# A change to a kernel

A Trainium2 kernel in Tile for eight cores. Each change is traced through the code before it is run; then its result is given, and at the end why.

## The inputs

From the reference program:

~~~python
kernel_name = 'mk_macaron_d1_jaxref_r8_4f45bb'
~~~

The reference program's inputs, by name, type and shape, before any split over the cores:

~~~text
L0_attn_x: bfloat16 [8, 1024, 128]
L0_attn_time_decay: bfloat16 [128]
L0_attn_time_first: bfloat16 [128]
L0_attn_time_mix_k: bfloat16 [1, 1, 128]
L0_attn_time_mix_v: bfloat16 [1, 1, 128]
L0_attn_time_mix_r: bfloat16 [1, 1, 128]
L0_attn_Wk: bfloat16 [128, 128]
L0_attn_Wv: bfloat16 [128, 128]
L0_attn_Wr: bfloat16 [128, 128]
L0_attn_Wo: bfloat16 [128, 128]
L0_ffn_Wq: bfloat16 [128, 512]
L0_ffn_Wkv: bfloat16 [128, 1024]
L0_ffn_Ws: bfloat16 [128, 8]
L0_ffn_Wo: bfloat16 [8, 64, 128]
L0_ffn_bo: bfloat16 [8, 128]
~~~

## The kernel

This version passes the check below.

~~~python
from concourse import bass, mybir
F32 = mybir.dt.float32
BF = mybir.dt.bfloat16
ACT = mybir.ActivationFunctionType
ALU = mybir.AluOpType
LN_S = 5.545177444479562
def input_shard_spec():
    return {"L0_attn_x": (("core_a", "core_b", "hbm"), None, None)}
class K:
    def __init__(self, tc, ins, outs, pools):
        self.tc, self.nc, self.ins, self.outs = tc, tc.nc, ins, outs
        self.const, self.work, self.big, self.psS, self.psA, self.psO = pools
        self.uid = 0
    def aux(self, shape, dtype=F32):
        self.uid += 1
        return self.psA.tile(list(shape), dtype, name="aux%d" % self.uid, tag="aux")
    def tmp(self, shape, dtype, tag, bufs=2):
        self.uid += 1
        return self.work.tile(list(shape), dtype, name="%s_%d" % (tag, self.uid), tag=tag, bufs=bufs)
    def setup(self):
        nc, ins, const = self.nc, self.ins, self.const
        P, G = "L0_attn_", "L0_ffn_"
        nc.scalar.preload_act_table_set("natural_log_exp_and_others")
        self.x0 = const.tile([128, 4, 2, 128], BF, name="x0")
        xv = ins[P + "x"][0].rearrange("(w p b) c -> p w b c", w=4, b=2)
        nc.sync.dma_start(out=self.x0[:, 0:1], in_=xv[:, 0:1])
        self.wkv = const.tile([128, 1024], BF, name="wkv")
        self.wq = const.tile([128, 512], BF, name="wq")
        self.ws = const.tile([128, 8], BF, name="ws")
        nc.scalar.dma_start(out=self.wq[:], in_=ins[G + "Wq"][:, :])
        nc.sync.dma_start(out=self.x0[:, 1:4], in_=xv[:, 1:4])
        nc.scalar.dma_start(out=self.wkv[:], in_=ins[G + "Wkv"][:, :])
        nc.sync.dma_start(out=self.ws[:], in_=ins[G + "Ws"][:, :])
        self.ident = const.tile([128, 128], BF, name="ident")
        nc.gpsimd.memset(self.ident[:], 0.0)
        nc.gpsimd.affine_select(
            out=self.ident[:], in_=self.ident[:], compare_op=ALU.not_equal, fill=1.0, base=0,
            pattern=[[-1, 128]], channel_multiplier=1)
        self.epsb = const.tile([128, 1], F32, name="epsb")
        nc.gpsimd.memset(self.epsb[:], 1e-5)
        self.tie = const.tile([128, 8, 2], F32, name="tie")
        nc.gpsimd.iota(self.tie[:], pattern=[[-1, 8], [0, 2]], base=0, channel_multiplier=0,
                       allow_small_or_imprecise_dtypes=True)
        nc.gpsimd.tensor_scalar(out=self.tie[:], in0=self.tie[:], scalar1=2.0 ** -21, scalar2=0.0, op0=ALU.mult, op1=ALU.add)
        self.ltri = const.tile([128, 128], BF, name="ltri")
        nc.gpsimd.memset(self.ltri[:], 0.0)
        nc.gpsimd.affine_select(
            out=self.ltri[:], in_=self.ltri[:], compare_op=ALU.is_ge, fill=1.0, base=0,
            pattern=[[-1, 128]], channel_multiplier=1)
        self.ones = const.tile([128, 128], BF, name="ones")
        nc.gpsimd.memset(self.ones[:], 1.0)
        self.iota2 = const.tile([128, 128, 2], BF, name="iota2")
        nc.gpsimd.iota(self.iota2[:], pattern=[[1, 128], [0, 2]], base=0, channel_multiplier=0,
                       allow_small_or_imprecise_dtypes=True)
        self.iotap = const.tile([128, 1], F32, name="iotap")
        nc.gpsimd.iota(self.iotap[:], pattern=[[0, 1]], base=0, channel_multiplier=1,
                       allow_small_or_imprecise_dtypes=True)
        self.vaug = [self.big.tile([128, 8, 8, 65], BF, name="vaug%d" % f) for f in range(2)]
        for v in self.vaug:
            nc.gpsimd.memset(v[:, :, :, 64:65], 1.0)
        self.lnsb = const.tile([128, 1], F32, name="lnsb")
        nc.gpsimd.memset(self.lnsb[:], -LN_S)
        self.xnt2 = self.big.tile([128, 1025], BF, name="xnt2")
        nc.gpsimd.memset(self.xnt2[:, 0:1], 0.0)
        self.aa = self.big.tile([128, 1025], F32, name="aa")
        self.bb = self.big.tile([128, 1025], F32, name="bb")
        nc.gpsimd.memset(self.aa[:, 0:1], 0.0)
        nc.gpsimd.memset(self.bb[:, 0:1], 0.0)
    def setup_m(self):
        nc, const = self.nc, self.const
        wT = const.tile([128, 2, 4, 128], BF, name="wT")
        for a, w in enumerate((self.wq, self.wkv)):
            pt = self.aux((128, 4, 128), BF)
            for hp in range(4):
                nc.tensor.transpose(pt[:, hp, :], w[:, hp * 128:hp * 128 + 128], self.ident[:])
            (nc.scalar.copy if a else nc.vector.tensor_copy)(wT[:, a], pt[:])
        self.M = const.tile([128, 2, 4, 128], BF, name="M")
        pm = self.psS.tile([128, 2, 4, 128], F32, name="pm", tag="S")
        for hp in range(4):
            for hb in range(2):
                s = slice(64 * hb, 64 * hb + 64)
                nc.tensor.matmul(pm[:, hb, hp, :], lhsT=wT[s, 0, hp, :], rhs=wT[s, 1, hp, :], start=True, stop=True)
        nc.scalar.copy(self.M[:], pm[:])
    def setup_late(self):
        nc, ins, const = self.nc, self.ins, self.const
        P, G = "L0_attn_", "L0_ffn_"
        self.wof = const.tile([128, 4, 128], BF, name="wof")
        nc.sync.dma_start(out=self.wof[:], in_=ins[G + "Wo"].rearrange("(a b) d e -> (b d) a e", b=2))
        boB = const.tile([16, 128], BF, name="boB")
        nc.sync.dma_start(out=boB[:], in_=ins[G + "bo"][:, :].unsqueeze(1).to_broadcast([8, 2, 128]))
        self.boblk = const.tile([16, 2, 128], BF, name="boblk")
        m2 = const.tile([16, 8, 2], F32, name="m2")
        nc.gpsimd.memset(m2[:], 0.0)
        nc.gpsimd.affine_select(
            out=m2[:], in_=m2[:], compare_op=ALU.not_equal, fill=1.0, base=0,
            pattern=[[-2, 8], [-1, 2]], channel_multiplier=1)
        sel2 = const.tile([16, 2], F32, name="sel2")
        nc.vector.tensor_reduce(out=sel2[:], in_=m2[:].rearrange("p h i -> p i h"), axis=mybir.AxisListType.X, op=ALU.add)
        for i in range(2):
            nc.gpsimd.tensor_scalar(out=self.boblk[:, i, :], in0=boB[:], scalar1=sel2[:, i:i + 1], scalar2=0.0,
                                    op0=ALU.mult, op1=ALU.add)
        def col(name, ap):
            raw = const.tile([128, 1], BF, name=name + "_b")
            nc.sync.dma_start(out=raw[:], in_=ap)
            t = const.tile([128, 1], F32, name=name)
            nc.gpsimd.tensor_copy(t[:], raw[:])
            return t
        td = col("td", ins[P + "time_decay"].rearrange("(p o) -> p o", o=1))
        self.u = col("tf", ins[P + "time_first"].rearrange("(p o) -> p o", o=1))
        mix = {n: col("mix" + n, ins[P + "time_mix_" + n].rearrange("a b (p o) -> p (a b o)", o=1)) for n in "kvr"}
        self.ew = const.tile([128, 1], F32, name="ew")
        nc.scalar.activation(self.ew[:], td[:], ACT.Exp)
        nc.scalar.activation(self.ew[:], self.ew[:], ACT.Exp, scale=-1.0)
        self.eu = const.tile([128, 1], F32, name="eu")
        nc.scalar.activation(self.eu[:], self.u[:], ACT.Exp)
        self.A, self.B = {}, {}
        pt = self.aux((128, 4, 128), BF)
        for k, (n, nm) in enumerate((("k", "Wk"), ("v", "Wv"), ("r", "Wr"), ("o", "Wo"))):
            raw = const.tile([128, 128], BF, name="raw" + n)
            nc.sync.dma_start(out=raw[:], in_=ins[P + nm][:, :])
            nc.tensor.transpose(pt[:, k, :], raw[:], self.ident[:])
        wt = const.tile([128, 4, 128], BF, name="wt")
        nc.vector.tensor_copy(wt[:], pt[:])
        self.wot = wt[:, 3, :]
        for k, n in enumerate("kvr"):
            om = const.tile([128, 1], F32, name="om" + n)
            nc.gpsimd.tensor_scalar(out=om[:], in0=mix[n][:], scalar1=-1.0, scalar2=1.0, op0=ALU.mult, op1=ALU.add)
            for d, s in ((self.A, mix[n]), (self.B, om)):
                d[n] = const.tile([128, 128], BF, name="AB%s%d" % (n, d is self.A))
                nc.gpsimd.tensor_scalar(out=d[n][:], in0=wt[:, k, :], scalar1=s[:], scalar2=0.0, op0=ALU.mult, op1=ALU.add)
    def layernorm(self, X, xn, w0, w1, engines):
        nc = self.nc
        V = nc.vector
        n = 2 * (w1 - w0)
        st = self.tmp([128, n, 6], F32, "st%d" % n)
        for k in range(n):
            V.bn_stats(st[:, k, :], X[:, w0 + k // 2, k % 2, :])
        sm, df, qq, rs, nb = (self.tmp([128, n], F32, t + str(n)) for t in ("sm", "df", "qq", "rs", "nb"))
        V.tensor_tensor(out=df[:], in0=st[:, :, 1], in1=st[:, :, 4], op=ALU.subtract)
        V.tensor_tensor(out=qq[:], in0=st[:, :, 2], in1=st[:, :, 5], op=ALU.add)
        V.tensor_tensor(out=df[:], in0=df[:], in1=df[:], op=ALU.mult)
        V.scalar_tensor_tensor(out=qq[:], in0=df[:], scalar=32.0, in1=qq[:], op0=ALU.mult, op1=ALU.add)
        nc.scalar.activation(rs[:], qq[:], ACT.Ln, bias=self.epsb[:], scale=1.0 / 128)
        nc.scalar.activation(rs[:], rs[:], ACT.Exp, scale=-0.5)
        V.tensor_tensor(out=sm[:], in0=st[:, :, 1], in1=st[:, :, 4], op=ALU.add)
        V.scalar_tensor_tensor(out=nb[:], in0=sm[:], scalar=-0.5, in1=rs[:], op0=ALU.mult, op1=ALU.mult)
        for k in range(n):
            o, i = xn[:, w0 + k // 2, k % 2, :], X[:, w0 + k // 2, k % 2, :]
            e = engines[k % len(engines)]
            if e == "A":
                nc.scalar.activation(o, i, ACT.Identity, bias=nb[:, k:k + 1], scale=rs[:, k:k + 1])
            else:
                (nc.vector if e == "V" else nc.gpsimd).tensor_scalar(
                    out=o, in0=i, scalar1=rs[:, k:k + 1], scalar2=nb[:, k:k + 1], op0=ALU.mult, op1=ALU.add)
    def transposed(self, xn, w):
        pt = self.aux((128, 2, 128), BF)
        for b in range(2):
            self.nc.tensor.transpose(pt[:, b, :], xn[:, w, b, :], self.ident[:])
        return pt
    def ffn_alloc(self, f):
        big = self.big
        s = type("F", (), {})()
        s.f = f
        s.xn = big.tile([128, 4, 2, 128], BF, name="xn%d" % f)
        s.xnT = big.tile([128, 4, 2, 128], BF, name="xnT%d" % f)
        s.v = self.vaug[f]
        s.scr = [self.nc.dram_tensor("scr%d_%d" % (f, w), [32, 128], BF) for w in range(4)]
        s.wpt, s.posB, s.wB, s.sel, s.G, s.selT, s.O = {}, {}, {}, {}, {}, {}, {}
        return s
    def ffn_tokens(self, s, w, vact):
        nc = self.nc
        V = nc.vector
        pt = self.transposed(s.xn, w)
        V.tensor_copy(s.xnT[:, w], pt[:])
        pl = self.aux((128, 2, 8))
        for b in range(2):
            nc.tensor.matmul(pl[:, b, :], lhsT=s.xnT[:, w, b, :], rhs=self.ws[:], start=True, stop=True)
        l = self.tmp([128, 8, 2], F32, "l")
        V.tensor_tensor(out=l[:], in0=pl[:].rearrange("p i h -> p h i"), in1=self.tie[:], op=ALU.add)
        top = self.tmp([128, 2, 8], F32, "top")
        for b in range(2):
            V.max(top[:, b, :], l[:, :, b])
        mask = self.tmp([128, 8, 2], BF, "mask")
        V.tensor_tensor(out=mask[:], in0=l[:], in1=top[:, :, 2].unsqueeze(1).to_broadcast([128, 8, 2]), op=ALU.is_ge)
        sg = self.tmp([128, 8, 2], F32, "sg")
        nc.scalar.activation(sg[:], l[:], ACT.Exp, scale=-1.0)
        pp = self.aux((128, 8, 2))
        nc.tensor.matmul(pp[:], lhsT=self.ltri[:], rhs=mask[:].rearrange("p h i -> p (h i)"), start=True, stop=False)
        nc.tensor.matmul(pp[:, :, 1], lhsT=self.ones[:], rhs=mask[:, :, 0], start=False, stop=True)
        wp = self.tmp([128, 2, 8, 2], BF, "wp")
        off = self.tmp([128, 8, 2], F32, "off")
        nc.gpsimd.tensor_scalar(out=off[:], in0=mask[:], scalar1=-256.0, scalar2=256.0, op0=ALU.mult, op1=ALU.add)
        V.tensor_tensor(out=wp[:, 1], in0=pp[:], in1=off[:], op=ALU.add)
        s.sel[w] = self.tmp([128, 8, 128, 2], BF, "sel", 2)
        V.tensor_tensor(
            out=s.sel[w][:], in0=self.iota2[:].unsqueeze(1).to_broadcast([128, 8, 128, 2]),
            in1=wp[:, 1].unsqueeze(2).to_broadcast([128, 8, 128, 2]), op=ALU.is_equal)
        V.tensor_scalar(out=sg[:], in0=sg[:], scalar1=1.0, scalar2=None, op0=ALU.add)
        V.reciprocal(sg[:], sg[:])
        V.scalar_tensor_tensor(out=wp[:, 0], in0=sg[:], scalar=0.5, in1=mask[:], op0=ALU.mult, op1=ALU.mult)
        pwt = self.aux((32, 128), BF)
        nc.tensor.transpose(pwt[:], wp[:].rearrange("p a h b -> p (a h b)"), self.ident[:])
        wpt = s.wpt[w] = self.tmp([32, 128], BF, "wpt", 5)
        V.tensor_copy(wpt[:], pwt[:])
        scr = s.scr[w]
        nc.sync.dma_start(out=scr[:, :], in_=wpt[:])
        s.posB[w] = self.tmp([128, 8, 256], BF, "posB", 3)
        nc.sync.dma_start(
            out=s.posB[w][:], in_=scr[16:32, :].rearrange("(o h b) t -> o h (b t)", o=1, h=8).to_broadcast([128, 8, 256]))
        s.wB[w] = self.tmp([128, 4, 256], BF, "wB", 3)
        for hb in range(2):
            nc.sync.dma_start(
                out=s.wB[w][64 * hb:64 * hb + 64],
                in_=scr[0:16, :].rearrange("(o a c b) t -> o c a (b t)", o=1, c=2, b=2)[:, hb].to_broadcast([64, 4, 256]))
        for b in range(2):
            pv = self.aux((128, 8, 64))
            nc.tensor.matmul(pv[:].rearrange("p h d -> p (h d)"), lhsT=s.xnT[:, w, b, :], rhs=self.wkv[:, 512:1024], start=True, stop=True)
            (nc.scalar.copy if vact[b] else V.tensor_copy)(s.v[:, 2 * w + b, :, 0:64], pv[:])
    def ffn_query(self, s, w):
        nc = self.nc
        xns = self.tmp([128, 8, 128], BF, "xns")
        Gs = s.G[w] = self.tmp([128, 8, 128], BF, "G")
        for a in range(2):
            px = self.aux((128, 4, 128))
            for b in range(2):
                nc.tensor.matmul(px[:], lhsT=s.xn[:, w, b, :], rhs=s.sel[w][:, 4 * a:4 * a + 4, :, b], start=(b == 0), stop=(b == 1))
            nc.vector.tensor_copy(xns[:, 4 * a:4 * a + 4], px[:])
        for a in range(2):
            pg = self.aux((128, 4, 128))
            for k in range(4):
                h = 4 * a + k
                nc.tensor.matmul(pg[:, k, :], lhsT=self.M[:, h % 2, h // 2, :], rhs=xns[:, h, :], start=True, stop=True)
            nc.scalar.copy(Gs[:, 4 * a:4 * a + 4], pg[:])
        s.selT[w] = self.tmp([128, 8, 256], BF, "selT")
        nc.vector.tensor_scalar(out=s.selT[w][:], in0=s.posB[w][:], scalar1=self.iotap[:], scalar2=None, op0=ALU.is_equal)
    def ffn_scores(self, s, w, j):
        nc = self.nc
        S = self.psS.tile([128, 2, 512], F32, name="S%d_%d_%d" % (s.f, w, j), tag="S")
        for a in range(2):
            nc.tensor.matmul(S[:, a, :], lhsT=s.xnT[:, j // 2, j % 2, :],
                             rhs=s.G[w][:, 4 * a:4 * a + 4].rearrange("p h t -> p (h t)"), start=True, stop=True)
        Pm = self.tmp([128, 8, 128], BF, "Pm", 3)
        nc.scalar.activation(Pm[:].rearrange("p (a h) t -> p a (h t)", a=2), S[:], ACT.Exp, scale=0.125)
        return Pm
    def ffn_values(self, s, w, j, Pm):
        if j == 0:
            s.O[w] = self.psO.tile([128, 2, 512], F32, name="O%d_%d" % (s.f, w), tag="O")
        for h in range(8):
            self.nc.tensor.matmul(s.O[w][:, h // 4, 65 * (h % 4):65 * (h % 4) + 65], lhsT=Pm[:, h, :], rhs=s.v[:, j, h, :],
                                  start=(j == 0 and h % 4 == 0), stop=(j == 7), skip_group_check=True)
    def ffn_finish(self, s, w, X, xout):
        nc = self.nc
        V = nc.vector
        O = s.O[w][:, :, 0:260].rearrange("p a (h d) -> p a h d", d=65)
        rc = self.tmp([128, 2, 4], F32, "rc")
        V.reciprocal(rc[:], O[:, :, :, 64])
        on = self.tmp([128, 2, 4, 64], BF, "on")
        V.tensor_tensor(out=on[:], in0=O[:, :, :, 0:64], in1=rc[:].unsqueeze(3).to_broadcast([128, 2, 4, 64]), op=ALU.mult)
        oT = self.tmp([128, 4, 256], BF, "oT")
        for a in range(2):
            pc = self.aux((128, 2, 256))
            for k in range(2):
                for hb in range(2):
                    h = 4 * a + 2 * k + hb
                    nc.tensor.matmul(pc[64 * hb:64 * hb + 64, k, :], lhsT=on[:, a, 2 * k + hb, :], rhs=s.selT[w][:, h, :], start=True, stop=True)
            V.tensor_tensor(out=oT[:, 2 * a:2 * a + 2], in0=pc[:], in1=s.wB[w][:, 2 * a:2 * a + 2], op=ALU.mult)
        py = self.aux((128, 2, 128))
        nc.tensor.matmul(py[:], lhsT=s.wpt[w][0:16, :], rhs=self.boblk[:], start=True, stop=False, skip_group_check=True)
        for b in range(2):
            for hp in range(4):
                nc.tensor.matmul(py[:, b, :], lhsT=oT[:, hp, 128 * b:128 * b + 128], rhs=self.wof[:, hp, :],
                                 start=False, stop=(hp == 3), skip_group_check=True)
        V.tensor_tensor(out=xout[:, w], in0=py[:], in1=X[:, w], op=ALU.add)
    def ffn_attention(self, s, X, xout, after):
        steps = [(w, j) for w in range(4) for j in range(8)]
        self.ffn_query(s, 0)
        Pm = {steps[0]: self.ffn_scores(s, 0, 0)}
        for k, (w, j) in enumerate(steps):
            if j == 2 and w + 1 < 4:
                self.ffn_query(s, w + 1)
            if k + 1 < len(steps):
                Pm[steps[k + 1]] = self.ffn_scores(s, *steps[k + 1])
            self.ffn_values(s, w, j, Pm.pop((w, j)))
            if j == 7:
                self.ffn_finish(s, w, X, xout)
                after(w)
    def rwkv(self, X, xn, xout, w):
        nc = self.nc
        V = nc.vector
        N = 256
        t0 = 256 * w
        xt = self.xnt2
        pt = self.transposed(xn, w)
        V.tensor_copy(xt[:, 1 + t0:1 + t0 + N].rearrange("c (p b) -> c b p", b=2), pt[:])
        pk, pr = self.aux((128, 2, N)), self.aux((128, N))
        for n, o in (("k", pk[:, 0, :]), ("v", pk[:, 1, :]), ("r", pr[:])):
            nc.tensor.matmul(o, lhsT=self.A[n][:], rhs=xt[:, 1 + t0:1 + t0 + N], start=True, stop=False)
            nc.tensor.matmul(o, lhsT=self.B[n][:], rhs=xt[:, t0:t0 + N], start=False, stop=True)
        E, Gk, er, Ev, Gv, den, num = (self.tmp([128, N], F32, t) for t in ("E", "Gk", "er", "Ev", "Gv", "den", "num"))
        nc.scalar.activation(E[:], pk[:, 0, :], ACT.Exp)
        V.tensor_tensor(out=Ev[:], in0=E[:], in1=pk[:, 1, :], op=ALU.mult)
        nc.scalar.activation(Gk[:], pk[:, 0, :], ACT.Exp, bias=self.u[:])
        nc.scalar.activation(er[:], pr[:], ACT.Exp, scale=-1.0)
        aa, bb = self.aa, self.bb
        for acc, d in ((bb, E), (aa, Ev)):
            V.tensor_tensor_scan(out=acc[:, 1 + t0:1 + t0 + N], data0=self.ew[:].to_broadcast([128, N]), data1=d[:],
                                 initial=acc[:, t0:t0 + 1] if w else 0.0, op0=ALU.mult, op1=ALU.add)
        nc.gpsimd.tensor_scalar(out=Gv[:], in0=Ev[:], scalar1=self.eu[:], scalar2=0.0, op0=ALU.mult, op1=ALU.add)
        nc.gpsimd.tensor_tensor(out=den[:], in0=Gk[:], in1=bb[:, t0:t0 + N], op=ALU.add)
        V.scalar_tensor_tensor(out=den[:], in0=er[:], scalar=1.0, in1=den[:], op0=ALU.add, op1=ALU.mult)
        nc.scalar.activation(den[:], den[:], ACT.Ln, scale=2.0 ** -8)
        nc.scalar.activation(den[:], den[:], ACT.Exp, scale=-1.0, bias=self.lnsb[:])
        nc.gpsimd.tensor_tensor(out=num[:], in0=Gv[:], in1=aa[:, t0:t0 + N], op=ALU.add)
        rw = self.tmp([128, N], BF, "rw")
        V.tensor_tensor(out=rw[:], in0=num[:], in1=den[:], op=ALU.mult)
        po = self.aux((128, 2, 128))
        rwv = rw[:].rearrange("c (p b) -> c b p", b=2)
        for b in range(2):
            nc.tensor.matmul(po[:, b, :], lhsT=rwv[:, b, :], rhs=self.wot, start=True, stop=True)
        V.tensor_tensor(out=xout[:, w], in0=po[:], in1=X[:, w], op=ALU.add)
    def run(self):
        nc, tc, big = self.nc, self.tc, self.big
        self.setup()
        shape = [128, 4, 2, 128]
        x1, x2 = big.tile(shape, F32, name="x1"), big.tile(shape, F32, name="x2")
        x3 = big.tile(shape, BF, name="x3")
        xnr = big.tile(shape, BF, name="xnr")
        f0, f1 = self.ffn_alloc(0), self.ffn_alloc(1)
        self.layernorm(self.x0, f0.xn, 0, 1, "VA")
        self.ffn_tokens(f0, 0, (1, 1))
        self.layernorm(self.x0, f0.xn, 1, 4, "VAPVAP")
        self.setup_m()
        for w in range(1, 4):
            self.ffn_tokens(f0, w, (1, 0))
        self.setup_late()
        def time_mix(w):
            self.layernorm(x1, xnr, w, w + 1, "P")
            self.rwkv(x1, xnr, x2, w)
            self.layernorm(x2, f1.xn, w, w + 1, "P")
            self.ffn_tokens(f1, w, (1, 0))
        self.ffn_attention(f0, self.x0, x1, lambda w: time_mix(w) if w < 3 else None)
        time_mix(3)
        every = big.tile([128, 4, 8, 256], BF, name="every")
        out = self.outs[0]
        with tc.collective(replica_groups=[list(range(8))], shared_outs=[every[:]], sems=4) as cc:
            def send(w):
                cc.remote_dma_broadcast_einops(every[:, w], x3[:, w].rearrange("p b c -> p (b c)"), remote_sem=cc.sems[w],
                                               repeat="R p f -> S p R f")
                cc.wait_inc(cc.sems[w], 16, acquire=[every[:, w]])
                ov = out.rearrange("r (w p b) c -> p w r (b c)", w=4, b=2)
                nc.sync.dma_start(out=ov[:, w], in_=every[:, w])
            self.ffn_attention(f1, x2, x3, send)
def kernel(tc, ins, outs):
    with (
        tc.sbuf_pool(name="const", bufs=1) as const,
        tc.sbuf_pool(name="work", bufs=1) as work,
        tc.sbuf_pool(name="big", bufs=1) as big,
        tc.psum_pool(name="psS", bufs=2) as psS,
        tc.psum_pool(name="psA", bufs=2) as psA,
        tc.psum_pool(name="psO", bufs=1) as psO,
    ):
        K(tc, ins, outs, (const, work, big, psS, psA, psO)).run()
~~~

## The check

Each version is built for the chip and then run in the instruction-level simulator with its race detector on. The run must end, and the outputs must be finite and agree with the reference within bounds. A version can fail by a data race, a semaphore race, a deadlock, NaN or inf, wrong values, a read of memory that it has not written, or a refusal by the build. The simulator fills memory that was never written with NaN and refuses most reads of bytes that still belong to an earlier tile. Tile gives a tile its slot at its first write; tiles of one tag take their slots in the order in which the code first writes them, while other ready work may be reordered; a deadlock over slots is found when the kernel is built.

## Change 1, to the kernel above

~~~diff
--- before.py
+++ after.py
@@ -20,17 +20,17 @@
     def setup(self):
         nc, ins, const = self.nc, self.ins, self.const
         P, G = "L0_attn_", "L0_ffn_"
-        nc.scalar.preload_act_table_set("natural_log_exp_and_others")
         self.x0 = const.tile([128, 4, 2, 128], BF, name="x0")
         xv = ins[P + "x"][0].rearrange("(w p b) c -> p w b c", w=4, b=2)
         nc.sync.dma_start(out=self.x0[:, 0:1], in_=xv[:, 0:1])
+        nc.sync.dma_start(out=self.x0[:, 1:4], in_=xv[:, 1:4])
         self.wkv = const.tile([128, 1024], BF, name="wkv")
         self.wq = const.tile([128, 512], BF, name="wq")
         self.ws = const.tile([128, 8], BF, name="ws")
+        nc.scalar.dma_start(out=self.ws[:], in_=ins[G + "Ws"][:, :])
         nc.scalar.dma_start(out=self.wq[:], in_=ins[G + "Wq"][:, :])
-        nc.sync.dma_start(out=self.x0[:, 1:4], in_=xv[:, 1:4])
         nc.scalar.dma_start(out=self.wkv[:], in_=ins[G + "Wkv"][:, :])
-        nc.sync.dma_start(out=self.ws[:], in_=ins[G + "Ws"][:, :])
+        nc.scalar.preload_act_table_set("natural_log_exp_and_others")
         self.ident = const.tile([128, 128], BF, name="ident")
         nc.gpsimd.memset(self.ident[:], 0.0)
         nc.gpsimd.affine_select(
@@ -73,7 +73,8 @@
             pt = self.aux((128, 4, 128), BF)
             for hp in range(4):
                 nc.tensor.transpose(pt[:, hp, :], w[:, hp * 128:hp * 128 + 128], self.ident[:])
-            (nc.scalar.copy if a else nc.vector.tensor_copy)(wT[:, a], pt[:])
+            nc.scalar.copy(wT[:, a], pt[:])
+            yield
         self.M = const.tile([128, 2, 4, 128], BF, name="M")
         pm = self.psS.tile([128, 2, 4, 128], F32, name="pm", tag="S")
         for hp in range(4):
@@ -81,6 +82,7 @@
                 s = slice(64 * hb, 64 * hb + 64)
                 nc.tensor.matmul(pm[:, hb, hp, :], lhsT=wT[s, 0, hp, :], rhs=wT[s, 1, hp, :], start=True, stop=True)
         nc.scalar.copy(self.M[:], pm[:])
+        yield
     def setup_late(self):
         nc, ins, const = self.nc, self.ins, self.const
         P, G = "L0_attn_", "L0_ffn_"
@@ -113,12 +115,14 @@
         nc.scalar.activation(self.ew[:], self.ew[:], ACT.Exp, scale=-1.0)
         self.eu = const.tile([128, 1], F32, name="eu")
         nc.scalar.activation(self.eu[:], self.u[:], ACT.Exp)
+        yield
         self.A, self.B = {}, {}
         pt = self.aux((128, 4, 128), BF)
         for k, (n, nm) in enumerate((("k", "Wk"), ("v", "Wv"), ("r", "Wr"), ("o", "Wo"))):
             raw = const.tile([128, 128], BF, name="raw" + n)
             nc.sync.dma_start(out=raw[:], in_=ins[P + nm][:, :])
             nc.tensor.transpose(pt[:, k, :], raw[:], self.ident[:])
+        yield
         wt = const.tile([128, 4, 128], BF, name="wt")
         nc.vector.tensor_copy(wt[:], pt[:])
         self.wot = wt[:, 3, :]
@@ -128,6 +132,7 @@
             for d, s in ((self.A, mix[n]), (self.B, om)):
                 d[n] = const.tile([128, 128], BF, name="AB%s%d" % (n, d is self.A))
                 nc.gpsimd.tensor_scalar(out=d[n][:], in0=wt[:, k, :], scalar1=s[:], scalar2=0.0, op0=ALU.mult, op1=ALU.add)
+            yield
     def layernorm(self, X, xn, w0, w1, engines):
         nc = self.nc
         V = nc.vector
@@ -138,11 +143,12 @@
         sm, df, qq, rs, nb = (self.tmp([128, n], F32, t + str(n)) for t in ("sm", "df", "qq", "rs", "nb"))
         V.tensor_tensor(out=df[:], in0=st[:, :, 1], in1=st[:, :, 4], op=ALU.subtract)
         V.tensor_tensor(out=qq[:], in0=st[:, :, 2], in1=st[:, :, 5], op=ALU.add)
+        V.tensor_tensor(out=sm[:], in0=st[:, :, 1], in1=st[:, :, 4], op=ALU.add)
         V.tensor_tensor(out=df[:], in0=df[:], in1=df[:], op=ALU.mult)
         V.scalar_tensor_tensor(out=qq[:], in0=df[:], scalar=32.0, in1=qq[:], op0=ALU.mult, op1=ALU.add)
         nc.scalar.activation(rs[:], qq[:], ACT.Ln, bias=self.epsb[:], scale=1.0 / 128)
         nc.scalar.activation(rs[:], rs[:], ACT.Exp, scale=-0.5)
-        V.tensor_tensor(out=sm[:], in0=st[:, :, 1], in1=st[:, :, 4], op=ALU.add)
+        yield
         V.scalar_tensor_tensor(out=nb[:], in0=sm[:], scalar=-0.5, in1=rs[:], op0=ALU.mult, op1=ALU.mult)
         for k in range(n):
             o, i = xn[:, w0 + k // 2, k % 2, :], X[:, w0 + k // 2, k % 2, :]
@@ -152,6 +158,7 @@
             else:
                 (nc.vector if e == "V" else nc.gpsimd).tensor_scalar(
                     out=o, in0=i, scalar1=rs[:, k:k + 1], scalar2=nb[:, k:k + 1], op0=ALU.mult, op1=ALU.add)
+        yield
     def transposed(self, xn, w):
         pt = self.aux((128, 2, 128), BF)
         for b in range(2):
@@ -165,13 +172,22 @@
         s.xnT = big.tile([128, 4, 2, 128], BF, name="xnT%d" % f)
         s.v = self.vaug[f]
         s.scr = [self.nc.dram_tensor("scr%d_%d" % (f, w), [32, 128], BF) for w in range(4)]
-        s.wpt, s.posB, s.wB, s.sel, s.G, s.selT, s.O = {}, {}, {}, {}, {}, {}, {}
+        s.wpt, s.posB, s.wB, s.sel, s.G, s.selT, s.O, s.P = {}, {}, {}, {}, {}, {}, {}, {}
         return s
-    def ffn_tokens(self, s, w, vact):
+    def ffn_keys(self, s, w):
+        pt = self.transposed(s.xn, w)
+        self.nc.vector.tensor_copy(s.xnT[:, w], pt[:])
+        yield
+    def ffn_v(self, s, w, vact):
+        nc = self.nc
+        for b in range(2):
+            pv = self.aux((128, 8, 64))
+            nc.tensor.matmul(pv[:].rearrange("p h d -> p (h d)"), lhsT=s.xnT[:, w, b, :], rhs=self.wkv[:, 512:1024], start=True, stop=True)
+            (nc.scalar.copy if vact[b] else nc.vector.tensor_copy)(s.v[:, 2 * w + b, :, 0:64], pv[:])
+            yield
+    def ffn_gate(self, s, w):
         nc = self.nc
         V = nc.vector
-        pt = self.transposed(s.xn, w)
-        V.tensor_copy(s.xnT[:, w], pt[:])
         pl = self.aux((128, 2, 8))
         for b in range(2):
             nc.tensor.matmul(pl[:, b, :], lhsT=s.xnT[:, w, b, :], rhs=self.ws[:], start=True, stop=True)
@@ -182,67 +198,72 @@
             V.max(top[:, b, :], l[:, :, b])
         mask = self.tmp([128, 8, 2], BF, "mask")
         V.tensor_tensor(out=mask[:], in0=l[:], in1=top[:, :, 2].unsqueeze(1).to_broadcast([128, 8, 2]), op=ALU.is_ge)
+        off = self.tmp([128, 8, 2], F32, "off")
+        V.tensor_scalar(out=off[:], in0=mask[:], scalar1=-256.0, scalar2=256.0, op0=ALU.mult, op1=ALU.add)
         sg = self.tmp([128, 8, 2], F32, "sg")
         nc.scalar.activation(sg[:], l[:], ACT.Exp, scale=-1.0)
+        yield
         pp = self.aux((128, 8, 2))
         nc.tensor.matmul(pp[:], lhsT=self.ltri[:], rhs=mask[:].rearrange("p h i -> p (h i)"), start=True, stop=False)
         nc.tensor.matmul(pp[:, :, 1], lhsT=self.ones[:], rhs=mask[:, :, 0], start=False, stop=True)
         wp = self.tmp([128, 2, 8, 2], BF, "wp")
-        off = self.tmp([128, 8, 2], F32, "off")
-        nc.gpsimd.tensor_scalar(out=off[:], in0=mask[:], scalar1=-256.0, scalar2=256.0, op0=ALU.mult, op1=ALU.add)
         V.tensor_tensor(out=wp[:, 1], in0=pp[:], in1=off[:], op=ALU.add)
         s.sel[w] = self.tmp([128, 8, 128, 2], BF, "sel", 2)
-        V.tensor_tensor(
-            out=s.sel[w][:], in0=self.iota2[:].unsqueeze(1).to_broadcast([128, 8, 128, 2]),
-            in1=wp[:, 1].unsqueeze(2).to_broadcast([128, 8, 128, 2]), op=ALU.is_equal)
+        for a in range(2):
+            V.tensor_tensor(
+                out=s.sel[w][:, 4 * a:4 * a + 4], in0=self.iota2[:].unsqueeze(1).to_broadcast([128, 4, 128, 2]),
+                in1=wp[:, 1, 4 * a:4 * a + 4].unsqueeze(2).to_broadcast([128, 4, 128, 2]), op=ALU.is_equal)
+        yield
         V.tensor_scalar(out=sg[:], in0=sg[:], scalar1=1.0, scalar2=None, op0=ALU.add)
         V.reciprocal(sg[:], sg[:])
         V.scalar_tensor_tensor(out=wp[:, 0], in0=sg[:], scalar=0.5, in1=mask[:], op0=ALU.mult, op1=ALU.mult)
+        yield
         pwt = self.aux((32, 128), BF)
         nc.tensor.transpose(pwt[:], wp[:].rearrange("p a h b -> p (a h b)"), self.ident[:])
         wpt = s.wpt[w] = self.tmp([32, 128], BF, "wpt", 5)
         V.tensor_copy(wpt[:], pwt[:])
         scr = s.scr[w]
         nc.sync.dma_start(out=scr[:, :], in_=wpt[:])
-        s.posB[w] = self.tmp([128, 8, 256], BF, "posB", 3)
+        s.posB[w] = self.tmp([128, 8, 256], BF, "posB", 4)
         nc.sync.dma_start(
             out=s.posB[w][:], in_=scr[16:32, :].rearrange("(o h b) t -> o h (b t)", o=1, h=8).to_broadcast([128, 8, 256]))
-        s.wB[w] = self.tmp([128, 4, 256], BF, "wB", 3)
+        s.wB[w] = self.tmp([128, 4, 256], BF, "wB", 4)
         for hb in range(2):
             nc.sync.dma_start(
                 out=s.wB[w][64 * hb:64 * hb + 64],
                 in_=scr[0:16, :].rearrange("(o a c b) t -> o c a (b t)", o=1, c=2, b=2)[:, hb].to_broadcast([64, 4, 256]))
-        for b in range(2):
-            pv = self.aux((128, 8, 64))
-            nc.tensor.matmul(pv[:].rearrange("p h d -> p (h d)"), lhsT=s.xnT[:, w, b, :], rhs=self.wkv[:, 512:1024], start=True, stop=True)
-            (nc.scalar.copy if vact[b] else V.tensor_copy)(s.v[:, 2 * w + b, :, 0:64], pv[:])
+        yield
     def ffn_query(self, s, w):
         nc = self.nc
         xns = self.tmp([128, 8, 128], BF, "xns")
-        Gs = s.G[w] = self.tmp([128, 8, 128], BF, "G")
         for a in range(2):
             px = self.aux((128, 4, 128))
             for b in range(2):
                 nc.tensor.matmul(px[:], lhsT=s.xn[:, w, b, :], rhs=s.sel[w][:, 4 * a:4 * a + 4, :, b], start=(b == 0), stop=(b == 1))
             nc.vector.tensor_copy(xns[:, 4 * a:4 * a + 4], px[:])
+            yield
+        Gs = self.tmp([128, 8, 128], BF, "G", 3)
         for a in range(2):
             pg = self.aux((128, 4, 128))
             for k in range(4):
                 h = 4 * a + k
                 nc.tensor.matmul(pg[:, k, :], lhsT=self.M[:, h % 2, h // 2, :], rhs=xns[:, h, :], start=True, stop=True)
             nc.scalar.copy(Gs[:, 4 * a:4 * a + 4], pg[:])
+            yield
+        s.G[w] = Gs
+    def ffn_selT(self, s, w):
         s.selT[w] = self.tmp([128, 8, 256], BF, "selT")
-        nc.vector.tensor_scalar(out=s.selT[w][:], in0=s.posB[w][:], scalar1=self.iotap[:], scalar2=None, op0=ALU.is_equal)
+        self.nc.vector.tensor_scalar(out=s.selT[w][:], in0=s.posB[w][:], scalar1=self.iotap[:], scalar2=None, op0=ALU.is_equal)
     def ffn_scores(self, s, w, j):
         nc = self.nc
         S = self.psS.tile([128, 2, 512], F32, name="S%d_%d_%d" % (s.f, w, j), tag="S")
         for a in range(2):
             nc.tensor.matmul(S[:, a, :], lhsT=s.xnT[:, j // 2, j % 2, :],
                              rhs=s.G[w][:, 4 * a:4 * a + 4].rearrange("p h t -> p (h t)"), start=True, stop=True)
-        Pm = self.tmp([128, 8, 128], BF, "Pm", 3)
+        Pm = s.P[w, j] = self.tmp([128, 8, 128], BF, "Pm", 12)
         nc.scalar.activation(Pm[:].rearrange("p (a h) t -> p a (h t)", a=2), S[:], ACT.Exp, scale=0.125)
-        return Pm
-    def ffn_values(self, s, w, j, Pm):
+    def ffn_values(self, s, w, j):
+        Pm = s.P.pop((w, j))
         if j == 0:
             s.O[w] = self.psO.tile([128, 2, 512], F32, name="O%d_%d" % (s.f, w), tag="O")
         for h in range(8):
@@ -256,6 +277,7 @@
         V.reciprocal(rc[:], O[:, :, :, 64])
         on = self.tmp([128, 2, 4, 64], BF, "on")
         V.tensor_tensor(out=on[:], in0=O[:, :, :, 0:64], in1=rc[:].unsqueeze(3).to_broadcast([128, 2, 4, 64]), op=ALU.mult)
+        yield
         oT = self.tmp([128, 4, 256], BF, "oT")
         for a in range(2):
             pc = self.aux((128, 2, 256))
@@ -264,6 +286,7 @@
                     h = 4 * a + 2 * k + hb
                     nc.tensor.matmul(pc[64 * hb:64 * hb + 64, k, :], lhsT=on[:, a, 2 * k + hb, :], rhs=s.selT[w][:, h, :], start=True, stop=True)
             V.tensor_tensor(out=oT[:, 2 * a:2 * a + 2], in0=pc[:], in1=s.wB[w][:, 2 * a:2 * a + 2], op=ALU.mult)
+        yield
         py = self.aux((128, 2, 128))
         nc.tensor.matmul(py[:], lhsT=s.wpt[w][0:16, :], rhs=self.boblk[:], start=True, stop=False, skip_group_check=True)
         for b in range(2):
@@ -271,85 +294,183 @@
                 nc.tensor.matmul(py[:, b, :], lhsT=oT[:, hp, 128 * b:128 * b + 128], rhs=self.wof[:, hp, :],
                                  start=False, stop=(hp == 3), skip_group_check=True)
         V.tensor_tensor(out=xout[:, w], in0=py[:], in1=X[:, w], op=ALU.add)
-    def ffn_attention(self, s, X, xout, after):
-        steps = [(w, j) for w in range(4) for j in range(8)]
-        self.ffn_query(s, 0)
-        Pm = {steps[0]: self.ffn_scores(s, 0, 0)}
-        for k, (w, j) in enumerate(steps):
-            if j == 2 and w + 1 < 4:
-                self.ffn_query(s, w + 1)
-            if k + 1 < len(steps):
-                Pm[steps[k + 1]] = self.ffn_scores(s, *steps[k + 1])
-            self.ffn_values(s, w, j, Pm.pop((w, j)))
-            if j == 7:
-                self.ffn_finish(s, w, X, xout)
-                after(w)
+        yield
     def rwkv(self, X, xn, xout, w):
         nc = self.nc
         V = nc.vector
+        P = nc.vector if w == 3 else nc.gpsimd
         N = 256
         t0 = 256 * w
         xt = self.xnt2
         pt = self.transposed(xn, w)
         V.tensor_copy(xt[:, 1 + t0:1 + t0 + N].rearrange("c (p b) -> c b p", b=2), pt[:])
+        yield
         pk, pr = self.aux((128, 2, N)), self.aux((128, N))
         for n, o in (("k", pk[:, 0, :]), ("v", pk[:, 1, :]), ("r", pr[:])):
             nc.tensor.matmul(o, lhsT=self.A[n][:], rhs=xt[:, 1 + t0:1 + t0 + N], start=True, stop=False)
             nc.tensor.matmul(o, lhsT=self.B[n][:], rhs=xt[:, t0:t0 + N], start=False, stop=True)
         E, Gk, er, Ev, Gv, den, num = (self.tmp([128, N], F32, t) for t in ("E", "Gk", "er", "Ev", "Gv", "den", "num"))
         nc.scalar.activation(E[:], pk[:, 0, :], ACT.Exp)
+        nc.scalar.activation(er[:], pr[:], ACT.Exp, scale=-1.0)
         V.tensor_tensor(out=Ev[:], in0=E[:], in1=pk[:, 1, :], op=ALU.mult)
-        nc.scalar.activation(Gk[:], pk[:, 0, :], ACT.Exp, bias=self.u[:])
-        nc.scalar.activation(er[:], pr[:], ACT.Exp, scale=-1.0)
+        yield
         aa, bb = self.aa, self.bb
+        P.tensor_scalar(out=Gk[:], in0=E[:], scalar1=self.eu[:], scalar2=0.0, op0=ALU.mult, op1=ALU.add)
+        P.tensor_scalar(out=Gv[:], in0=Ev[:], scalar1=self.eu[:], scalar2=0.0, op0=ALU.mult, op1=ALU.add)
         for acc, d in ((bb, E), (aa, Ev)):
             V.tensor_tensor_scan(out=acc[:, 1 + t0:1 + t0 + N], data0=self.ew[:].to_broadcast([128, N]), data1=d[:],
                                  initial=acc[:, t0:t0 + 1] if w else 0.0, op0=ALU.mult, op1=ALU.add)
-        nc.gpsimd.tensor_scalar(out=Gv[:], in0=Ev[:], scalar1=self.eu[:], scalar2=0.0, op0=ALU.mult, op1=ALU.add)
-        nc.gpsimd.tensor_tensor(out=den[:], in0=Gk[:], in1=bb[:, t0:t0 + N], op=ALU.add)
+        yield
+        P.tensor_tensor(out=den[:], in0=Gk[:], in1=bb[:, t0:t0 + N], op=ALU.add)
         V.scalar_tensor_tensor(out=den[:], in0=er[:], scalar=1.0, in1=den[:], op0=ALU.add, op1=ALU.mult)
         nc.scalar.activation(den[:], den[:], ACT.Ln, scale=2.0 ** -8)
         nc.scalar.activation(den[:], den[:], ACT.Exp, scale=-1.0, bias=self.lnsb[:])
-        nc.gpsimd.tensor_tensor(out=num[:], in0=Gv[:], in1=aa[:, t0:t0 + N], op=ALU.add)
+        P.tensor_tensor(out=num[:], in0=Gv[:], in1=aa[:, t0:t0 + N], op=ALU.add)
+        yield
         rw = self.tmp([128, N], BF, "rw")
         V.tensor_tensor(out=rw[:], in0=num[:], in1=den[:], op=ALU.mult)
+        yield
         po = self.aux((128, 2, 128))
         rwv = rw[:].rearrange("c (p b) -> c b p", b=2)
         for b in range(2):
             nc.tensor.matmul(po[:, b, :], lhsT=rwv[:, b, :], rhs=self.wot, start=True, stop=True)
         V.tensor_tensor(out=xout[:, w], in0=po[:], in1=X[:, w], op=ALU.add)
+        yield
+    def spawn(self, gen):
+        self.active.append(gen)
+        return gen
+    def tick(self, n=1):
+        for _ in range(n):
+            for g in list(self.active):
+                if g in self.active and next(g, self) is self:
+                    self.active.remove(g)
+    def ensure(self, gen):
+        for _ in gen:
+            pass
+        if gen in self.active:
+            self.active.remove(gen)
     def run(self):
         nc, tc, big = self.nc, self.tc, self.big
+        self.active = []
         self.setup()
         shape = [128, 4, 2, 128]
         x1, x2 = big.tile(shape, F32, name="x1"), big.tile(shape, F32, name="x2")
         x3 = big.tile(shape, BF, name="x3")
         xnr = big.tile(shape, BF, name="xnr")
         f0, f1 = self.ffn_alloc(0), self.ffn_alloc(1)
-        self.layernorm(self.x0, f0.xn, 0, 1, "VA")
-        self.ffn_tokens(f0, 0, (1, 1))
-        self.layernorm(self.x0, f0.xn, 1, 4, "VAPVAP")
-        self.setup_m()
-        for w in range(1, 4):
-            self.ffn_tokens(f0, w, (1, 0))
-        self.setup_late()
-        def time_mix(w):
-            self.layernorm(x1, xnr, w, w + 1, "P")
-            self.rwkv(x1, xnr, x2, w)
-            self.layernorm(x2, f1.xn, w, w + 1, "P")
-            self.ffn_tokens(f1, w, (1, 0))
-        self.ffn_attention(f0, self.x0, x1, lambda w: time_mix(w) if w < 3 else None)
-        time_mix(3)
+        def seq(*gens):
+            for g in gens:
+                yield from g
+        first = seq(self.layernorm(self.x0, f0.xn, 0, 1, "VA"), self.ffn_keys(f0, 0), self.ffn_gate(f0, 0))
+        sm = self.setup_m()
+        rest = seq(self.layernorm(self.x0, f0.xn, 1, 4, "PAPAPA"), self.ffn_v(f0, 0, (1, 1)))
+        others = {w: seq(self.ffn_keys(f0, w), self.ffn_v(f0, w, (1, 0))) for w in range(1, 4)}
+        gates = {w: self.ffn_gate(f0, w) for w in range(1, 4)}
+        next(first)
+        next(first)
+        next(sm)
+        next(first)
+        next(sm)
+        next(first)
+        self.ensure(sm)
+        next(rest)
+        next(first)
+        q = {(0, w): self.ffn_query(f0, w) for w in range(4)}
+        q.update({(1, w): self.ffn_query(f1, w) for w in range(4)})
+        next(rest)
+        self.ensure(q[0, 0])
+        self.ensure(first)
+        self.ensure(rest)
+        pre = {}
+        def mix_keys(w):
+            yield from self.ffn_finish(f0, w, self.x0, x1)
+            yield from self.layernorm(x1, xnr, w, w + 1, "VA" if w == 3 else "P")
+            yield from self.rwkv(x1, xnr, x2, w)
+            yield from self.layernorm(x2, f1.xn, w, w + 1, "VA" if w == 3 else "P")
+            yield from self.ffn_keys(f1, w)
+            yield from self.ffn_v(f1, w, (1, 0))
+            pre["k", w] = True
+        def mix(w):
+            yield from mix_keys(w)
+            yield from self.ffn_gate(f1, w)
+        mixes = {w: mix(w) for w in range(4)}
+        late = self.setup_late()
+        steps = [(w, j) for w in range(4) for j in range(8)]
+        for k, (w, j) in enumerate(steps):
+            if w == 0 and j % 2 == 0 and j:
+                self.ensure(others[j // 2])
+                self.spawn(gates[j // 2])
+            if (w, j) == (0, 1):
+                self.spawn(late)
+            if j == 0:
+                self.ensure(q[0, w])
+            self.ffn_scores(f0, w, j)
+            if k >= 2:
+                pw, pj = steps[k - 2]
+                self.ffn_values(f0, pw, pj)
+                if pj == 7:
+                    self.spawn(mixes[pw])
+            if j == 4:
+                self.ffn_selT(f0, w)
+                if w < 3:
+                    self.ensure(gates[w + 1])
+                    self.spawn(q[0, w + 1])
+            self.tick()
         every = big.tile([128, 4, 8, 256], BF, name="every")
         out = self.outs[0]
+        ov = out.rearrange("r (w p b) c -> p w r (b c)", w=4, b=2)
         with tc.collective(replica_groups=[list(range(8))], shared_outs=[every[:]], sems=4) as cc:
             def send(w):
+                yield from self.ffn_finish(f1, w, x2, x3)
                 cc.remote_dma_broadcast_einops(every[:, w], x3[:, w].rearrange("p b c -> p (b c)"), remote_sem=cc.sems[w],
                                                repeat="R p f -> S p R f")
                 cc.wait_inc(cc.sems[w], 16, acquire=[every[:, w]])
-                ov = out.rearrange("r (w p b) c -> p w r (b c)", w=4, b=2)
                 nc.sync.dma_start(out=ov[:, w], in_=every[:, w])
-            self.ffn_attention(f1, x2, x3, send)
+                yield
+            scores = [(0, j) for j in range(6)] + [(1, j) for j in range(6)]
+            scores += [(w, j) for w in range(2) for j in (6, 7)] + [(w, j) for w in (2, 3) for j in range(8)]
+            values = [(w, j) for w in range(4) for j in range(8)]
+            for pw, pj in steps[-2:]:
+                self.ffn_values(f0, pw, pj)
+            self.spawn(mixes[3])
+            self.ensure(mixes[0])
+            self.spawn(q[1, 0])
+            done, v = set(), 0
+            for k, (w, j) in enumerate(scores):
+                if j == 0:
+                    self.ensure(mixes[w])
+                    self.ensure(q[1, w])
+                while ("k", j // 2) not in pre:
+                    self.tick()
+                self.ffn_scores(f1, w, j)
+                done.add((w, j))
+                n = 0
+                while v < 32 and values[v] in done and (v + 2 <= len(done)) and n < 2:
+                    if values[v] == (w, j) or (len(done) < 32 and v + 2 > len(done)):
+                        break
+                    vw, vj = values[v]
+                    self.ffn_values(f1, vw, vj)
+                    v += 1
+                    n += 1
+                    if vj == 3:
+                        self.ffn_selT(f1, vw)
+                    if vj == 7:
+                        self.spawn(send(vw))
+                        break
+                if (w, j) in ((0, 1), (1, 5), (2, 3)):
+                    self.ensure(mixes[w + 1])
+                    self.spawn(q[1, w + 1])
+                self.tick()
+            while v < 32:
+                vw, vj = values[v]
+                self.ffn_values(f1, vw, vj)
+                v += 1
+                if vj == 3:
+                    self.ffn_selT(f1, vw)
+                if vj == 7:
+                    self.spawn(send(vw))
+            while self.active:
+                self.tick()
 def kernel(tc, ins, outs):
     with (
         tc.sbuf_pool(name="const", bufs=1) as const,
~~~

### Trace

1. The diff in order.
   - `setup`: reorders the loads, moves `ws` to the scalar queue, puts the table preload after them.
   - `setup_m`, `setup_late`, `layernorm`, `ffn_finish`, `rwkv`, `ffn_query`: become generators. `sm` is computed earlier; `layernorm` for w 1..3 uses "PAPAPA".
   - `ffn_tokens`: split into `ffn_keys`, `ffn_v` and `ffn_gate`. `off` moves to Vector, `sel` is written in two halves, posB and wB go from 3 to 4 buffers.
   - `ffn_query`: G goes from 2 to 3 buffers; `ffn_selT` is split off. `ffn_scores`: Pm goes from 3 to 12.
   - `rwkv`: Gk becomes E*eu; its helper ops run on Vector at w=3.
   - `run`: a scheduler made of `spawn`, `tick` and `ensure`, with a new order of f1 scores and values.

2. Startup. `first` is layernorm (2 yields), keys (1), gate (4). The calls give ln seg 1, ln seg 2, `sm` a=0, keys, `sm` a=1, gate seg 1, then `ensure(sm)` writes M. After `next(rest)`, `next(first)` runs gate seg 2, which writes `s.sel[0]`. `ensure(q[0, 0])` then reads sel[0], xn[0] and M, all written, and running it to exhaustion executes `s.G[w] = Gs`. `ensure(first)` gives posB, wB and wpt for w=0, and `ensure(rest)` gives v tiles 0 and 1. The second `next(rest)` has finished xn for w 1..3.

3. First f0 loop. Scores at (0,2), (0,4), (0,6) need xnT of blocks 1, 2, 3; `self.ensure(others[j // 2])` precedes each and also writes v. `late` is spawned at (0,1) and has 5 yields, so it ends by the tick of (0,6). Its results wof, boblk, A, B, ew and eu are first needed by mixes[0], spawned at k=9. Closed.

4. Does any aux tile stay open across a yield with two slots? Only `pt` in `setup_late`: transposed at the tick of (0,2), copied at the tick of (0,3). Between them comes gates[1] seg 1 with one aux, `pl`, consumed inside its own segment. At (0,3) the main line touches only S, Pm and O. Two live tiles, two slots. In `rwkv`, pk and pr are both read (E, er, Ev) before the yield.

5. O has one slot. Is the next O written before the last one's readers are in the code? In f0, value (0,7) falls at k=9, `spawn(mixes[0])`, and the tick at the end of k=9 runs finish seg 1 (rc and on, all the reads of O). Value (1,0) comes at k=10. The last f0 pair is followed by `spawn(mixes[3])`; the tick after f1's first score runs its seg 1, and value (0,0) of f1 comes one step later.

6. f1 values by hand, D being the scores done. At k=1, D=2, v becomes 1. At k=6, value (0,5), v=6. At k=7..11, (0,6) has no score, so nothing runs. k=12 breaks on equality. k=13 gives (0,6), v=7. k=14 gives (0,7), spawns send(0), breaks, ticks. k=15, 16, 17 take two each, v=14. k=18 gives (1,6), (1,7), spawns send(1), ticks; k=19 starts (2,0). At k=23 v=23; k=24 gives (2,7), spawns and ticks; k=25 starts (3,0). At k=31 v reaches 31.
   The final loop has no tick, which could place a new O ahead of a pending finish. Only (3,7) remains, so no new O is written there. Closed.

7. Pm. The open count peaks at k=13 (D=14, v=6), k=14 (D=15, v=7) and k=15 (D=16, v=8), 8 in each case, under 12. The lag of two in f0 needs 3.

8. sel has two slots. f0: sel[2] is written at the tick of (0,5), after q[0,0]. sel[3] is written at the tick of (0,7); q[0,1], spawned at (0,4), reads sel[1] at ticks (0,4) and (0,5). For mixes the yields before the gate number 3+2+6+2+1+2=16, so sel comes on tick 18. mixes[0] meets that at k=26; f0's sel[2] was read by q[0,2], ensured at (2,0). f1 sel[1] is reached through `ensure(mixes[1])` at k=1 after q[0,3]. f1 sel[2] comes at about k=4, after q[1,0] at k=0. f1 sel[3] comes later than q[1,1], spawned at k=1 and ensured at k=6. Every old reader precedes the new writer in code.

9. selT has two slots. f1 selT[0] at k=4 needs f0 selT[2], whose finish seg 2 ran at k=26 of the first loop. selT[2] at k=20 needs f1 selT[0]: send(0) ticks at k=14 and 15. selT[3], near k=28, needs send(1) seg 2 at k=19. posB for w=2 and w=3 exists by `ensure(mixes[2])` at k=11 and `ensure(mixes[3])` at k=19. posB and wB with four slots reuse f0's w for f1's w, after selT w and finish w. Five wpt slots give f1 w=1 the slot of f0 w=0, already read.

10. G has three slots: f1 G[2] is written around k=13 while G[0] and G[1] may live, in a third slot. G[3] is spawned at k=19, after G[0]'s last score at k=13.

11. State between blocks. rwkv w reads `acc[:, t0:t0 + 1]` and `xt[:, t0:...]` left by w-1. mixes[0] to [2] start 8 ticks apart and mixes[3] 7 after mixes[2]; all move one segment per tick, and `ensure` only advances the earliest. So each scan follows its predecessor's. Layernorm 2 of w and layernorm 1 of w+1 overlap: two tiles per tag, two slots. Mask and wp of overlapping gates: gates[2] runs seg 3 at tick (0,6) before gates[3] runs seg 1.

12. The wait on `("k", j // 2)`. At k=4, pre holds 0 and 1; mixes[2] is at tick 11 and is active, so the ticks reach 17 and set `pre["k", 2]`. At k=12 mixes[3] is active or done. No endless Python loop.

13. Values. Gk=exp(k)*exp(u) equals exp(k+u); both factors were already computed before. The two sel halves cover heads 0..3 and 4..7. `sm` moved earlier reads only st. GpSimd's new operands are SBUF, which the Trainium skill's PSUM page requires, as it bars that engine from PSUM; E and Ev are SBUF tiles.

14. Space. Growth is 18 KiB (Pm) + 4 (posB) + 2 (wB) + 2 (G) = 26 KiB. Const is near 16 KiB, big near 62, work near 98: about 177 KiB, against roughly 208 usable on the Trainium skill's SBUF page. PSUM stays 4+2+2 = 8 banks.

15. Collective. Each send finishes block w, broadcasts, waits on its own `cc.sems[w]`, then stores; all eight cores run one order and nothing before a broadcast depends on a later one. `while self.active` drains every send inside the `with`. mixes[1] and mixes[2] now run partly inside that block and mixes[3] wholly; nothing printed forbids it.

16. Weighing. No fault was met. The riskiest access is the single O slot in the reordered f1 values, closed by the `break` after `self.spawn(send(vw))` followed by `self.tick()`, with only (3,7) left over. The remaining doubt is compute inside the collective block and slot order under the scheduler. The forecast is a pass.

Verdict before the run: it passes the check (chance of passing: 82 in 100).

### Result

The version passed the check.

## Why change 1 passed

A near version read memory that it had not written, or went out of bounds:

~~~text
concourse.bass_interp.WorkerFailure: Worker process crashed during simulation: 1 (exit code 1), 2 (exit code 1), 3 (exit code 1), 4 (exit code 1), 5 (exit code 1), 6 (exit code 1), 7 (exit code 1), 8 (exit code 1)
Worker 1 raised RuntimeError: Attempt to read data for sbuf tensor xnT1_162 (id: 30) accessed memory that's uninitialized
(The other workers' errors are in this exception's `raised`, and on stderr.)
~~~

From that version to this one:

~~~diff
--- before.py
+++ after.py
@@ -441,7 +441,6 @@
                     self.ensure(mixes[w])
                     self.ensure(q[1, w])
-                if j == 6 and w == 0:
-                    while ("k", 3) not in pre:
-                        self.tick()
+                while ("k", j // 2) not in pre:
+                    self.tick()
                 self.ffn_scores(f1, w, j)
                 done.add((w, j))
~~~

The most exposed read is `lhsT=s.xnT[:, j // 2, j % 2, :]` in the f1 scores. Scores for (0,4) are issued at k=4 and need block 2 of f1's `xnT`, which only `mixes[2]` writes. In the passing kernel before the change, `time_mix(3)` ran before `self.ffn_attention(f1, x2, x3, send)`, so all four blocks were written first.

`mixes[2]` is spawned at k=25 of the first loop. It gets 7 ticks there and 4 more for k=0 to 3 of the second loop, so 11 segments have run by k=4. The `ffn_keys` segment is the 14th (3+2+6+2+1). The line `while ("k", j // 2) not in pre:` therefore ticks 6 more times, to segment 17, where `pre["k", 2]` is set.

The near version guarded only `j == 6 and w == 0`, that is block 3, so (0,4) was issued three segments before the write. Its message names `xnT1` as uninitialized. It names neither block nor score, so (0,4) is likely the read; by the count it is the first possible one.

The deciding rule comes from the code and the message: a dependency reaches back only to writers already issued in code order, so a read placed ahead of the only writer of its bytes finds them unwritten.

On a chip. No chip run of this version is shown, and a pass in the simulator leaves that open.

The trace in hindsight. The forecast was right. Step 12 decided it: it counted `mixes[2]` at 11 ticks at k=4 and saw the loop reach 17 and set `pre["k", 2]`. Recounted, both hold. It asked only whether the loop ends, and never said that without it the score would read block 2 before segment 14. Step 16 named the O slot as the riskiest access instead.



The pass settles, for the simulator, both doubts left in step 16: compute traced inside the collective block and slot order under the scheduler. The space total in step 14 was an estimate, and the build accepted it.

To carry over. When a generator scheduler moves consumers ahead of producers that used to finish first, count for each block the producer's segments against the ticks before its first read. A guard on the last block does not cover the earlier ones.
